# A change to a kernel

A Trainium2 kernel in raw Bass. Each change is traced through the code before it is run; then its result is given, and at the end why.

## The inputs

From the reference program:

~~~python
kernel_name = 'mk_early_fusion_d1_tok_img768_r4_259458'
~~~

The reference program's inputs, by name, type and shape:

~~~text
x: float32 [8, 3, 224, 224]
txt: float32 [8, 128, 192]
L0_tok_w: float32 [192, 768]
L0_tok_b: float32 [192]
L0_tok_cls_token: float32 [1, 1, 192]
L0_tok_pos_embedding: float32 [1, 730, 192]
L0_attn_W1: float32 [192, 384]
L0_attn_b1: float32 [384]
L0_attn_W2: float32 [192, 384]
L0_attn_b2: float32 [384]
L0_attn_conv_w: float32 [384, 1, 4]
L0_attn_conv_b: float32 [384]
L0_attn_Wf: float32 [384, 192]
L0_attn_bf: float32 [192]
L0_attn_A: float32 [384, 16]
L0_attn_WB: float32 [384, 16]
L0_attn_bB: float32 [16]
L0_attn_WC: float32 [384, 16]
L0_attn_bC: float32 [16]
L0_attn_WD: float32 [384, 384]
L0_attn_bD: float32 [384]
L0_attn_Dvec: float32 [384]
L0_ffn_phi: float32 [192, 64, 1]
L0_ffn_scale: float32 [1]
L0_ffn_w1: float32 [64, 192, 768]
L0_ffn_b1: float32 [64, 768]
L0_ffn_w2: float32 [64, 768, 192]
L0_ffn_b2: float32 [64, 192]
~~~

## The kernel

This version passes the check below. Parts that the changes do not touch are left out, as marked.

~~~python
from contextlib import ExitStack
import concourse.bass as bass
from concourse import mybir
F32 = mybir.dt.float32
F32R = mybir.dt.float32r
ALU = mybir.AluOpType
ACT = mybir.ActivationFunctionType
AX = mybir.AxisListType
B = 8
P = 128
D = 192
HALF = D // 2
HID = 384
CT = HID // P
TAPS = 4
GRID = 27
NPATCH = GRID * GRID
NIMG = NPATCH + 1
NTXT = 128
SEQ = NIMG + NTXT
BLOCKS = (GRID + 1) * GRID
CH = 3
TILES = 7
TOK = TILES * P
LASTP = NPATCH - 5 * P
CLS = 5 * P + LASTP
TXT0 = 6 * P
SPLIT = 430
LSPLIT = TOK // 2
EXP = 64
FF = 768
KJ = FF // P
GROUP = 8
NG = EXP // GROUP
PAIRS = GROUP // 2
# ... lines 36 to 41 stand in the diff
SEG = ((0, NIMG), (TXT0, TOK))
def now(x):
    return x() if callable(x) else x
def build(nc, xp, txt, wt, tb, cls, pos, w1, w2, chan, wf, bf, phi, scale, ew1, eb1, ew2, eb2, out):
    with ExitStack() as ctx:
# ... lines 47 to 50 left out
        H = sb("H", [P, B, TILES, D])
        CTt = sb("CTt", [P, B, TOK])
        XT = sb("XT", [P, 2, B, EXP])
        RC = sb("RC", [P, B, TILES])
        ident = sb("ident", [P, P])
# ... lines 56 to 63 stand in the diff
            def take(name, shape, dt=F32):
                size = 4
                for n in shape[1:]:
                    size *= n
                t = nc.alloc_sbuf_tensor_at(name, shape, dt, offset=at[0])
                at[0] += (size + 31) // 32 * 32
# ... lines 70 to 72 left out
        one = arena()
        X = one("X", [P, CH, BLOCKS])
        Wt = one("Wt", [P, CH, 2, D])
        PB = one("PB", [P, 6, D])
        W12 = one("W12", [HALF, 2, 2 * HID])
        CHAN = one("CHAN", [P, CT, TAPS + 3])
        Wf = one("Wf", [P, CT, D])
        BF = one("BF", [P, D])
        PHI = one("PHI", [HALF, 2, EXP])
        PHN = one("PHN", [HALF, 2, 2 * EXP])
# ... lines 83 to 85 left out
        XN = one("XN", [P, TILES, D])
        XN2 = one("XN2", [P, TILES, D])
        XNT = one("XNT", [HALF, 2, SEQ])
        CB, TBb = XN[:, 0, :], XN[:, 1, :]
        ones = XNT[:, 0, 0:HALF]
# ... lines 91 to 97 stand in the diff
        CS = one("CS", [P, TILES, EXP])
        CE = one("CE", [P, TILES, 2 * EXP])
        XS = one("XS", [EXP, 4 * EXP])
        st1 = one("st1", [P, TILES, 6])
# ... lines 102 to 105 left out
        st2 = one("st2", [P, TILES, 6])
# ... lines 107 to 117 left out
        es = one("es", [P, 2])
        esum = one("esum", [P, 1])
        erec = one("erec", [P, 1])
# ... lines 121 to 127 stand in the diff
        HB = two("HB", [P, KJ * EXP])
        HG = two("HG", [P, KJ * EXP])
        HH = two("HH", [P, KJ, GROUP, 2, B], F32R)
# ... lines 131 to 145 stand in the diff
        in_x = sem("in_x")
        pos_ready, cls_ready, zeroed, id_ready, a_pad = (sem(n) for n in ("pos_ready", "cls_ready", "zeroed", "id_ready", "a_pad"))
        phi_sq, phi_sum, phi_root, phi_clip, phi_rec, phi_sc, phi_ready = (sem("phi" + n) for n in "abcdefg")
        emb_done, emb_used = sem("emb_done"), sem("emb_used")
        stats1, mean1, var1, root1, rstd1, norm1 = (sem(n) for n in ("stats1", "mean1", "var1", "root1", "rstd1", "norm1"))
        stats2, mean2, var2, root2, len2, norm2 = (sem(n) for n in ("stats2", "mean2", "var2", "root2", "len2", "norm2"))
        xnt_ready, x2t_ready = sem("xnt_ready"), sem("x2t_ready")
        w_done, w_used, a_ready, g_ready = sem("w_done"), sem("w_used"), sem("a_ready"), sem("g_ready")
        tap_done, conv_done, silu_done, ag_ready = sem("tap_done"), sem("conv_done"), sem("silu_done"), sem("ag_ready")
        bf_added, wf_done, wf_used = sem("bf_added"), sem("wf_done"), sem("wf_used")
        xb_done = [sem("xb_done0"), sem("xb_done1")]
        xb_used = [sem("xb_used0"), sem("xb_used1")]
        le_ready, max_ready, exp_done, pad_done, rec_done, d_ready = (sem(n) for n in ("le_ready", "max_ready", "exp_done", "pad_done", "rec_done", "d_ready"))
# ... lines 159 to 170 stand in the diff
        def hold(eng, held):
            eng.sem_inc(held, 1)
        def load_w1(sp, s, e0):
            dst = stage(s).rearrange("p (k h) -> p k h", k=3)
            sp.dma_start(dst[:, 0:2, :], ew1[bass.ds(e0, 2), 0:P, :].rearrange("e d h -> d e h")).then_inc(staged[s], 16)
            sp.dma_start(dst[0:64, 2, :], ew1[bass.ds(e0, 1), P:D, :].rearrange("e d h -> (e d) h")).then_inc(staged[s], 16)
            sp.dma_start(dst[64:P, 2, :], ew1[bass.ds(e0 + 1, 1), P:D, :].rearrange("e d h -> (e d) h")).then_inc(staged[s], 16)
        def load_w2(sp, s, e0):
            dst = stage(s).rearrange("p (c e n) -> p c e n", c=3, e=2)
            src = ew2[bass.ds(e0, 2), :, :].rearrange("e (p c j) d -> p c e (j d)", c=3, j=2)
            for c in range(3):
                sp.dma_start(dst[:, c, :, :], src[:, c, :, :]).then_inc(staged[s], 16)
        with nc.Block() as block:
            @block.sync
            def _(sp):
                n_const = [0]
                def const(dst, src):
                    sp.dma_start(dst, src).then_inc(in_const, 16)
# ... lines 189 to 195 stand in the diff
                sp.dma_start(PB[:, 0:5, :], pos[1:1 + 5 * P, :].rearrange("(t p) d -> p t d", p=P)).then_inc(in_pos, 16)
                sp.dma_start(PB[0:LASTP, 5, :], pos[1 + 5 * P:NIMG, :]).then_inc(in_pos, 16)
                sp.dma_start(PB[LASTP:LASTP + 1, 5, :], pos[0:1, :]).then_inc(in_pos, 16)
                sp.dma_start(TBb[:, :], tb.unsqueeze(0).broadcast_to([P, D])).then_inc(in_pos, 16)
                sp.dma_start(CB[0:LASTP, :], tb.unsqueeze(0).broadcast_to([LASTP, D])).then_inc(in_pos, 16)
                sp.dma_start(CB[LASTP:LASTP + 1, :], cls).then_inc(in_pos, 16)
# ... lines 202 to 205 left out
                const(Wf[:, :, :], wf.rearrange("(c p) d -> p c d", p=P))
                const(BF[:, :], bf.unsqueeze(0).broadcast_to([P, D]))
                const(PHI[:, :, :], phi.rearrange("(s q) n o -> q s (n o)", s=2))
                const(SC[:, :], scale.unsqueeze(0).broadcast_to([HALF, 1]))
                const(b1T[:, :, :], eb1)
                const(b2e[:, :], eb2)
# ... lines 212 to 218 stand in the diff
            N_CONST = 11 * 16
            @block.gpsimd
            def _(pool):
                nc.gpsimd.memset(H[:, :, 5, :], 0.0).then_inc(zeroed, 1)
                nc.gpsimd.memset(ident[:, :], 0.0).then_inc(id_ready, 1)
                nc.gpsimd.memset(A[:, :, 0:TAPS - 1], 0.0).then_inc(a_pad, 1)
                nc.gpsimd.memset(AG[:, :, CLS + 1:TXT0], 0.0).then_inc(a_pad, 1)
                pool.wait_ge(id_ready, 1)
                nc.gpsimd.affine_select(out=ident[:, :], in_=ident[:, :], compare_op=ALU.not_equal, fill=1.0,
                                        base=0, pattern=[[-1, P]], channel_multiplier=1).then_inc(id_ready, 1)
                nc.gpsimd.memset(ones[:, :], 1.0).then_inc(id_ready, 1)
                pool.wait_ge(in_const, N_CONST)
                def add_bf(b):
                    pool.wait_ge(norm1, b * TILES + TILES)
                    h = H[:, bass.ds(b, 1), :, :].rearrange("p o t d -> p (o t) d")
                    nc.gpsimd.tensor_tensor(h, h, BF[:, :].unsqueeze(1).broadcast_to([P, TILES, D]), ALU.add).then_inc(bf_added, 1)
                def gate(b):
                    wait(pool, pad_done, b * 1)
                    for c in range(CT):
# ... lines 238 to 276 stand in the diff
                                at = s * 256 + (t % 2) * P
                                mm = nc.tensor.transpose(bank(X_BANK + j)[0:HALF, at:at + P], src[:, t, s * HALF:(s + 1) * HALF], ident[:, :])
                        mm.then_inc(xb_done[j], 1)
                def mixer_in(b, first, last):
                    pe.wait_ge(xnt_ready, b * 5 + 5)
                    for i in range(first, last):
                        c, half = i // 2, i % 2
                        lo, hi = (0, SPLIT) if half == 0 else (SPLIT, SEQ)
                        wait(pe, w_used, b * 12 + (i - 1))
                        for s in range(2):
                            mm = nc.tensor.matmul(bank(W_BANK + i % 2)[:, 0:hi - lo], W12[:, s, c * P:(c + 1) * P], XNT[:, s, lo:hi],
                                                  start=(s == 0), stop=(s == 1))
                        mm.then_inc(w_done, 1)
# ... lines 290 to 337 stand in the diff
                for s in range(2):
# ... lines 339 to 376 stand in the diff
                        elif q == 2:
                            nc.scalar.activation(XNT[:, :, 513:NIMG], src[:, :, 0:P + LASTP], ACT.Identity).then_inc(xnt_ready, 1)
                            nc.scalar.activation(XNT[:, :, 0:1], src[:, :, P + LASTP:P + LASTP + 1], ACT.Identity).then_inc(xnt_ready, 1)
                        else:
# ... lines 381 to 390 stand in the diff
                        nc.scalar.activation(A[:, c, TAPS - 1 + lo:TAPS - 1 + hi], bank(W_BANK + i % 2)[:, 0:hi - lo], ACT.Identity,
# ... lines 392 to 399 stand in the diff
                    for c in range(CT):
                        bias = CHAN[:, c, TAPS + 2:TAPS + 3]
                        act.wait_ge(w_done, b * 12 + (6 + 2 * c + 1))
                        src = bank(W_BANK)
                        nc.scalar.activation(AG[:, c, CLS:CLS + 1], src[:, 0:1], ACT.Silu, bias=bias)
                        nc.scalar.activation(AG[:, c, 0:SPLIT - 1], src[:, 1:SPLIT], ACT.Silu, bias=bias).then_inc(w_used, 1)
                        act.wait_ge(w_done, b * 12 + (6 + 2 * c + 2))
                        src = bank(W_BANK + 1)
                        nc.scalar.activation(AG[:, c, SPLIT - 1:NPATCH], src[:, 0:NIMG - SPLIT], ACT.Silu, bias=bias)
# ... lines 409 to 449 stand in the diff
                act.wait_ge(in_const, N_CONST)
                act.wait_ge(phi_sum, 1)
                nc.scalar.activation(pn[:, :], bank(W_BANK)[0:HALF, 0:EXP], ACT.Sqrt).then_inc(phi_root, 1)
# ... lines 453 to 489 stand in the diff
                        nc.vector.bn_aggr(mv1[:, t, :], st1[:, t, :]).then_inc(mean1, 1)
                    dve.wait_ge(mean1, b * TILES + TILES)
                    nc.vector.tensor_scalar(ve1[:, :], mv1[:, :, 1], EPS_LN, None, ALU.add).then_inc(var1, 1)
                    dve.wait_ge(root1, b + 1)
                    nc.vector.reciprocal(rs1[:, :], sd1[:, :]).then_inc(rstd1, 1)
                    dve.wait_ge(rstd1, b + 1)
                    for t in range(TILES):
                        nc.vector.tensor_scalar(XN[:, t, :], row(b, t), mv1[:, t, 0:1], rs1[:, t:t + 1], ALU.subtract, ALU.mult).then_inc(norm1, 1)
# ... lines 498 to 505 stand in the diff
                            mm = nc.vector.scalar_tensor_tensor(out=cv, in0=A[:, c, k:k + SEQ], scalar=CHAN[:, c, k:k + 1], in1=cv, op0=ALU.mult, op1=ALU.add)
# ... lines 507 to 522 stand in the diff
                        nc.vector.bn_aggr(mv2[:, t, :], st2[:, t, :]).then_inc(mean2, 1)
                    dve.wait_ge(mean2, b * TILES + TILES)
                    nc.vector.tensor_scalar(ve2[:, 0, :], mv2[:, :, 1], EPS_LN, None, ALU.add).then_inc(var2, 1)
                    nc.vector.tensor_scalar(ve2[:, 1, :], mv2[:, :, 1], float(D), None, ALU.mult).then_inc(var2, 1)
                    dve.wait_ge(root2, b + 1)
                    nc.vector.reciprocal(rs2[:, :], sd2[:, 0, :]).then_inc(len2, 1)
                    dve.wait_ge(len2, b * 5 + 1)
                    nc.vector.tensor_tensor(nr2[:, :], sd2[:, 1, :], rs2[:, :], ALU.mult).then_inc(len2, 1)
                    dve.wait_ge(len2, b * 5 + 2)
                    nc.vector.tensor_scalar(nq2[:, :], nr2[:, :], EPS_L2, None, ALU.max).then_inc(len2, 1)
                    dve.wait_ge(len2, b * 5 + 3)
                    nc.vector.reciprocal(ri2[:, :], nq2[:, :]).then_inc(len2, 1)
                    dve.wait_ge(len2, b * 5 + 4)
                    nc.vector.tensor_tensor(sc2[:, :], rs2[:, :], ri2[:, :], ALU.mult).then_inc(len2, 1)
# ... lines 537 to 579 stand in the diff
                dve.wait_ge(in_const, N_CONST)
                nc.vector.tensor_tensor(PSQ[:, :, :], PHI[:, :, :], PHI[:, :, :], ALU.mult).then_inc(phi_sq, 1)
# ... lines 582 to 588 left out
                for s in range(2):
                    nc.vector.tensor_tensor(PHN[:, s, :].rearrange("p (r n) -> p r n", r=2), PHI[:, s, :].unsqueeze(1).broadcast_to([HALF, 2, EXP]),
                                            pr[:, :].unsqueeze(1).broadcast_to([HALF, 2, EXP]), ALU.mult).then_inc(phi_ready, 1)
                dve.wait_ge(pos_ready, 2)
                dve.wait_ge(in_cls, 16)
                norm_in(0)
# ... lines 595 to 616 stand in the diff
        ys_ready, sel_ready = sem("ys_ready"), sem("sel_ready")
        ys_sent = [sem(f"ys_sent{p}") for p in range(PAIRS)]
        yb_ready, o_done, o_ready, stored = sem("yb_ready"), sem("o_done"), sem("o_ready"), sem("stored")
        def unit_w1(g, p):
            return p if isinstance(g, int) and g == 0 else g * 8 + (2 * p - 4)
# ... lines 622 to 631 left out
        with nc.Block() as block:
            @block.sync
            def _(sp):
                def load(g, p, second):
                    k = unit_w2(g, p) if second else unit_w1(g, p)
                    wait(sp, w_spent, k * 3 - 21)
                    if second:
# ... lines 639 to 644 stand in the diff
                with sp.Fori(2, NG) as g:
                    for p in range(PAIRS):
                        load(g, p, False)
                        load(g, p, True)
                for p in range(PAIRS):
# ... lines 650 to 887 left out
~~~

## The check

Each version is built for the chip and then run in the instruction-level simulator with its race detector on. The run must end, and the outputs must be finite and agree with the reference within bounds. A version can fail by a data race, a semaphore race, a deadlock, NaN or inf, wrong values, a read of memory that it has not written, or a refusal by the build. The simulator fills memory that was never written with NaN and refuses most reads of bytes that still belong to an earlier tile.

## Change 1, to the kernel above

~~~diff
--- before.py
+++ after.py
@@ -36,6 +36,7 @@
 UNIT = 3 * FF
 CHUNK = UNIT // 3
 SLOTS = 8
+EARLY = 3
 HIS = 6
 EPS_LN = 1e-5
 EPS_L2 = 1e-12
@@ -56,8 +57,8 @@
         b1T = sb("b1T", [P, EXP, KJ])
         b2e = sb("b2e", [EXP, D])
         stage_lo_at = (now(nc.sbuf_base) + 31) // 32 * 32
-        stage_lo = nc.alloc_sbuf_tensor_at("stage_lo", [P, 4, UNIT], F32, offset=stage_lo_at)
-        base = stage_lo_at + 4 * UNIT * 4
+        stage_lo = nc.alloc_sbuf_tensor_at("stage_lo", [P, EARLY, UNIT], F32, offset=stage_lo_at)
+        base = stage_lo_at + EARLY * UNIT * 4
         end = now(nc.sbuf_usable_end)
         def arena():
             at = [base]
@@ -91,7 +92,7 @@
         X2T = one("X2T", [HALF, 2, TOK])
         PSQ = X2T[:, :, 0:EXP]
         A = one("A", [P, CT, TAPS - 1 + SEQ])
-        CV = one("CV", [P, 2, SEQ])
+        CV = one("CV", [P, CT, SEQ])
         AG = one("AG", [P, CT, TOK])
         LE = one("LE", [P, TOK])
         DT = one("DT", [P, TILES, EXP])
@@ -121,7 +122,7 @@
         rmx = one("rmx", [P, TILES])
         rsm = one("rsm", [P, TILES])
         two = arena()
-        stage_hi = two("stage_hi", [P, 4, UNIT])
+        stage_hi = two("stage_hi", [P, SLOTS - EARLY, UNIT])
         WH = two("WH", [P, HIS, CHUNK], F32R)
         XPD = two("XPD", [P, 12 * P + 416], F32R)
         HS = two("HS", [P, FF])
@@ -131,15 +132,19 @@
         SEL = two("SEL", [P, 96])
         YS = two("YS", [P, PAIRS, 2 * D])
         YB = two("YB", [P, B, D])
-        low_lo = nc.alloc_sbuf_tensor_at("low_lo", [P, 4, UNIT], F32R, offset=stage_lo_at)
-        low_hi = nc.alloc_sbuf_tensor_at("low_hi", [P, 4, UNIT], F32R, offset=base)
+        low_lo = nc.alloc_sbuf_tensor_at("low_lo", [P, EARLY, UNIT], F32R, offset=stage_lo_at)
+        low_hi = nc.alloc_sbuf_tensor_at("low_hi", [P, SLOTS - EARLY, UNIT], F32R, offset=base)
         def stage(s):
-            return stage_lo[:, s, :] if s < 4 else stage_hi[:, s - 4, :]
+            return stage_lo[:, s, :] if s < EARLY else stage_hi[:, s - EARLY, :]
         def low(s):
-            return low_lo[:, s, :] if s < 4 else low_hi[:, s - 4, :]
+            return low_lo[:, s, :] if s < EARLY else low_hi[:, s - EARLY, :]
         PS = ctx.enter_context(nc.psum_tensor("PS", [P, 8, 512], F32))
         def bank(i):
             return PS[:, i, :]
+        def slot(first, t):
+            return PS[:, first + t // 2 % 2, (t % 2) * 256:(t % 2) * 256 + D]
+        def both(first, q):
+            return PS[:, first + q % 2, :].rearrange("p (t n) -> p t n", t=2)[:, :, 0:D]
         W_BANK, E_BANK, F_BANK, X_BANK = 0, 2, 4, 6
         H_BANK, T_BANK, Y_BANK, O_BANK = 0, 2, 4, 6
         in_const, in_pos, in_cls = sem("in_const"), sem("in_pos"), sem("in_cls")
@@ -159,12 +164,17 @@
         rmax_done, dt_ready, cs_ready, ce_ready, rsum_done, xs_ready = (sem(n) for n in ("rmax_done", "dt_ready", "cs_ready", "ce_ready", "rsum_done", "xs_ready"))
         staged = [sem(f"staged{s}") for s in range(SLOTS)]
         held_pe, held_dve, held_pool = sem("held_pe"), sem("held_dve"), sem("held_pool")
-        def uses_c(b):
-            return 0 if isinstance(b, int) and b == 0 else b * 8 - 6
-        def uses_e1(b):
-            return b * 8 + (2 if isinstance(b, int) and b == B - 1 else 4)
-        def uses_e2(b):
-            return b * 8 + (5 if isinstance(b, int) and b == B - 1 else 7)
+        PER_STEP = (9, 7)
+        def uses(s, j):
+            if isinstance(s, int) and s == B:
+                return 4 + PER_STEP[j] * (B - 1) - 2
+            return s * PER_STEP[j] + (4 - PER_STEP[j])
+        def uses_norm1(b, j):
+            if isinstance(b, int) and b < 2:
+                return 2 * b
+            return uses(b - 1, j) + (6 - j)
+        def uses_inputs(s):
+            return uses(s, 0) + (8 if not isinstance(s, int) or s < B - 1 else 6)
         def wait(eng, s, n):
             if not isinstance(n, int) or n > 0:
                 eng.wait_ge(s, n)
@@ -189,7 +199,7 @@
                     n_const[0] += 1
                 def load_x(b):
                     if not (isinstance(b, int) and b == 0):
-                        sp.wait_ge(emb_done, b * 6)
+                        sp.wait_ge(emb_done, b * 3)
                     sp.dma_start(X[:, :, :], xp[bass.ds(b, 1), :, :, :].rearrange("o p c n -> (o p) c n")).then_inc(in_x, 16)
                 load_x(0)
                 const(Wt[:, :, :, :], wt)
@@ -212,7 +222,7 @@
                 sp.wait_ge(pos_ready, 2)
                 sp.wait_ge(zeroed, 1)
                 sp.dma_start(H[LASTP:LASTP + 1, :, 5, :], PB[LASTP:LASTP + 1, 5, :].unsqueeze(1).broadcast_to([1, B, D])).then_inc(in_cls, 16)
-                for p in range(PAIRS):
+                for p in range(EARLY):
                     load_w1(sp, p, 2 * p)
                 with sp.Fori(1, B) as b:
                     load_x(b)
@@ -238,39 +248,42 @@
                         pool.wait_ge(silu_done, b * CT + c + 1)
                         pool.wait_ge(g_ready, b * CT + c + 1)
                         for dst, src in ((slice(0, NPATCH), slice(1, NIMG)), (slice(CLS, CLS + 1), slice(0, 1)), (slice(TXT0, TOK), slice(NIMG, SEQ))):
-                            nc.gpsimd.tensor_tensor(AG[:, c, dst], AG[:, c, dst], CV[:, c % 2, src], ALU.mult).then_inc(ag_ready, 1)
-                def zero_pad(b, after):
-                    if after:
-                        pool.wait_ge(bf_added, b + 2)
-                    else:
-                        pool.wait_ge(ag_ready, b * 9 + 9)
-                    pool.wait_ge(le_ready, b * 2 + 2)
+                            nc.gpsimd.tensor_tensor(AG[:, c, dst], AG[:, c, dst], CV[:, c, src], ALU.mult).then_inc(ag_ready, 1)
+                def zero_pad(s):
+                    pool.wait_ge(ag_ready, s * 9)
+                    wait(pool, bf_added, B if isinstance(s, int) and s >= B - 1 else s + 1)
+                    pool.wait_ge(le_ready, s * 2)
                     hold(pool, held_pool)
                     nc.gpsimd.memset(LE[EXP:P, CLS + 1:TXT0], 0.0).then_inc(pad_done, 1)
                 add_bf(0)
-                with pool.Fori(0, B - 1) as b:
+                gate(0)
+                add_bf(1)
+                with pool.Fori(1, B - 1) as b:
+                    zero_pad(b)
                     gate(b)
                     add_bf(b + 1)
-                    zero_pad(b, True)
+                zero_pad(B - 1)
                 gate(B - 1)
-                zero_pad(B - 1, False)
+                zero_pad(B)
             @block.tensor
             def _(pe):
                 def embed(b):
                     pe.wait_ge(in_x, b * 16 + 16)
                     for t in range(6):
                         m = P if t < 5 else LASTP
-                        wait(pe, emb_used, b * 6 + (t - 1))
+                        if t % 2 == 0:
+                            wait(pe, emb_used, b * 3 + t // 4)
                         for c in range(CH):
                             for r in range(2):
                                 at = r * GRID + t * P
-                                mm = nc.tensor.matmul(bank(E_BANK + t % 2)[0:m, 0:D], X[:, c, at:at + m], Wt[:, c, r, :],
+                                mm = nc.tensor.matmul(slot(E_BANK, t)[0:m], X[:, c, at:at + m], Wt[:, c, r, :],
                                                       start=(c + r == 0), stop=(c == CH - 1 and r == 1))
-                        mm.then_inc(emb_done, 1)
+                        if t % 2:
+                            mm.then_inc(emb_done, 1)
                 def transposes(src, normed, count, n0):
                     for q in range(4):
                         j = q % 2
-                        wait(pe, xb_used[j], n0 + q // 2)
+                        wait(pe, xb_used[j], n0[j] + q // 2)
                         for t in range(2 * q, min(2 * q + 2, TILES)):
                             pe.wait_ge(normed, count + t + 1)
                             for s in range(2):
@@ -290,48 +303,56 @@
                 def mixer_out(b):
                     pe.wait_ge(ag_ready, b * 9 + 9)
                     for t in range(TILES):
-                        wait(pe, wf_used, b * TILES + (t if t == 0 else t - 1))
+                        if t % 2 == 0:
+                            wait(pe, wf_used, b * 4 + (t // 2 - 1))
                         for c in range(CT):
-                            mm = nc.tensor.matmul(bank(F_BANK + t % 2)[:, 0:D], AG[:, c, t * P:(t + 1) * P], Wf[:, c, :],
+                            mm = nc.tensor.matmul(slot(F_BANK, t), AG[:, c, t * P:(t + 1) * P], Wf[:, c, :],
                                                   start=(c == 0), stop=(c == CT - 1))
-                        mm.then_inc(wf_done, 1)
-                def logits(b):
-                    n0 = uses_e1(b)
-                    transposes(XN2, norm2, b * TILES, n0)
-                    pe.wait_ge(x2t_ready, b * 4 + 4)
+                        if t % 2 or t == TILES - 1:
+                            mm.then_inc(wf_done, 1)
+                def norm2_rows(s):
+                    transposes(XN2, norm2, s * TILES - TILES, (uses(s, 0), uses(s, 1)))
+                def logits(s):
+                    pe.wait_ge(x2t_ready, s * 4)
                     for j in range(2):
-                        pe.wait_ge(xb_used[j], n0 + 2)
-                        for s in range(2):
-                            mm = nc.tensor.matmul(bank(X_BANK + j)[:, 0:LSPLIT], PHN[:, s, :], X2T[:, s, j * LSPLIT:(j + 1) * LSPLIT],
-                                                  start=(s == 0), stop=(s == 1))
+                        pe.wait_ge(xb_used[j], uses(s, j) + 2)
+                        for h in range(2):
+                            mm = nc.tensor.matmul(bank(X_BANK + j)[:, 0:LSPLIT], PHN[:, h, :], X2T[:, h, j * LSPLIT:(j + 1) * LSPLIT],
+                                                  start=(h == 0), stop=(h == 1))
                         mm.then_inc(xb_done[j], 1)
-                def softmax_rows(b):
-                    n0 = uses_e2(b)
-                    pe.wait_ge(d_ready, b + 1)
-                    for j in range(2):
-                        pe.wait_ge(xb_used[j], n0)
-                        for t in range(4 * j, min(4 * j + 4, TILES)):
-                            mm = nc.tensor.transpose(bank(X_BANK + j)[:, (t % 4) * P:(t % 4 + 1) * P], LE[:, t * P:(t + 1) * P], ident[:, :])
+                def logit_rows(s):
+                    pe.wait_ge(le_ready, s * 2)
+                    pe.wait_ge(xb_used[0], uses(s, 0) + 3)
+                    hold(pe, held_pe)
+                    for t in range(TILES):
+                        mm = nc.tensor.transpose(bank(X_BANK)[:, t * EXP:(t + 1) * EXP], LE[0:EXP, t * P:(t + 1) * P], ident[0:EXP, 0:EXP])
+                    mm.then_inc(xb_done[0], 1)
+                def softmax_turns(s):
+                    pe.wait_ge(d_ready, s * 1)
+                    pe.wait_ge(xb_used[1], uses(s, 1) + 3)
+                    hold(pe, held_pe)
+                    for t in range(TILES):
+                        mm = nc.tensor.transpose(bank(X_BANK + 1)[:, t * EXP:(t + 1) * EXP], LE[EXP:P, t * P:(t + 1) * P], ident[EXP:P, EXP:P])
+                    mm.then_inc(xb_done[1], 1)
+                    pe.wait_ge(ce_ready, s * 1)
+                    for j, tiles in ((0, range(0, 4)), (1, range(4, TILES))):
+                        pe.wait_ge(xb_used[j], uses(s, j) + 4)
+                        for t in tiles:
+                            mm = nc.tensor.transpose(bank(X_BANK + j)[:, (t % 4) * P:(t % 4 + 1) * P], CE[:, t, :], ident[:, :])
                         mm.then_inc(xb_done[j], 1)
-                def dispatch(b):
-                    n0 = uses_e2(b)
-                    pe.wait_ge(dt_ready, b * 2 + 2)
-                    pe.wait_ge(xb_used[0], n0 + 1)
+                def inputs(s):
+                    pe.wait_ge(dt_ready, s * 1)
+                    pe.wait_ge(xb_used[0], uses(s, 0) + 5)
                     for t in range(TILES):
                         mm = nc.tensor.matmul(bank(X_BANK)[0:EXP, 0:D], DT[:, t, :], XN2[:, t, :], start=(t == 0), stop=(t == TILES - 1))
                     mm.then_inc(xb_done[0], 1)
-                    pe.wait_ge(ce_ready, b + 1)
-                    for j, tiles, n in ((1, range(0, 4), n0 + 1), (0, range(4, TILES), n0 + 2)):
-                        pe.wait_ge(xb_used[j], n)
-                        for t in tiles:
-                            mm = nc.tensor.transpose(bank(X_BANK + j)[:, (t % 4) * P:(t % 4 + 1) * P], CE[:, t, :], ident[:, :])
-                        mm.then_inc(xb_done[j], 1)
-                    pe.wait_ge(xs_ready, b * 2 + 2)
-                    pe.wait_ge(xb_used[1], n0 + 2)
+                def inputs_turn(s):
+                    pe.wait_ge(xs_ready, s * 2)
+                    pe.wait_ge(xb_used[0], uses_inputs(s))
                     hold(pe, held_pe)
-                    for s in range(2):
-                        mm = nc.tensor.transpose(bank(X_BANK + 1)[:, s * EXP:(s + 1) * EXP], XS[:, s * P:(s + 1) * P], ident[0:EXP, 0:EXP])
-                    mm.then_inc(xb_done[1], 1)
+                    for h in range(2):
+                        mm = nc.tensor.transpose(bank(X_BANK)[:, h * EXP:(h + 1) * EXP], XS[:, h * P:(h + 1) * P], ident[0:EXP, 0:EXP])
+                    mm.then_inc(xb_done[0], 1)
                 pe.wait_ge(in_const, N_CONST)
                 pe.wait_ge(id_ready, 3)
                 pe.wait_ge(phi_sq, 1)
@@ -339,38 +360,50 @@
                     mm = nc.tensor.matmul(bank(W_BANK)[0:HALF, 0:EXP], ones[:, :], PSQ[:, s, :], start=(s == 0), stop=(s == 1))
                 mm.then_inc(phi_sum, 1)
                 embed(0)
-                transposes(XN, norm1, 0, 0)
+                transposes(XN, norm1, 0, (0, 0))
                 pe.wait_ge(phi_root, 1)
                 pe.wait_ge(phi_ready, 2)
                 def step(b, before, after):
-                    mixer_in(b, 0, 6)
-                    if before:
-                        softmax_rows(b - 1)
+                    mixer_in(b, 0, 2)
+                    if before:
+                        norm2_rows(b)
+                    mixer_in(b, 2, 4)
+                    if before:
+                        logits(b)
+                    mixer_in(b, 4, 6)
+                    if before:
+                        logit_rows(b)
                     mixer_in(b, 6, 12)
                     if before:
-                        dispatch(b - 1)
+                        softmax_turns(b)
                     if after:
                         embed(b + 1)
                     mixer_out(b)
+                    if before:
+                        inputs(b)
                     if after:
-                        transposes(XN, norm1, b * TILES + TILES, uses_c(b + 1))
-                    logits(b)
+                        transposes(XN, norm1, b * TILES + TILES, (uses_norm1(b + 1, 0), uses_norm1(b + 1, 1)))
+                    if before:
+                        inputs_turn(b)
                 step(0, False, True)
                 with pe.Fori(1, B - 1) as b:
                     step(b, True, True)
                 step(B - 1, True, False)
-                softmax_rows(B - 1)
-                dispatch(B - 1)
+                norm2_rows(B)
+                logits(B)
+                logit_rows(B)
+                softmax_turns(B)
+                inputs(B)
+                inputs_turn(B)
             @block.scalar
             def _(act):
                 def root1_(b):
                     act.wait_ge(var1, b + 1)
                     nc.scalar.activation(sd1[:, :], ve1[:, :], ACT.Sqrt).then_inc(root1, 1)
                 def keep_xnt(b):
-                    n0 = uses_c(b)
                     for q in range(4):
                         j = q % 2
-                        act.wait_ge(xb_done[j], n0 + (q // 2 + 1))
+                        act.wait_ge(xb_done[j], uses_norm1(b, j) + (q // 2 + 1))
                         src = bank(X_BANK + j)[0:HALF, :].rearrange("p (s n) -> p s n", s=2)
                         if q < 2:
                             nc.scalar.activation(XNT[:, :, 1 + q * 256:1 + (q + 1) * 256], src, ACT.Identity).then_inc(xnt_ready, 1)
@@ -381,10 +414,11 @@
                             nc.scalar.activation(XNT[:, :, NIMG:SEQ], src[:, :, 0:P], ACT.Identity).then_inc(xnt_ready, 1)
                         act.wait_ge(xnt_ready, b * 5 + (q + 1 if q < 2 else q + 2))
                         act.sem_inc(xb_used[j], 1)
-                def keep_a(b):
-                    act.wait_ge(a_pad, 2)
-                    wait(act, conv_done, b * CT)
-                    for i in range(6):
+                def keep_a(b, first, last):
+                    if first == 0:
+                        act.wait_ge(a_pad, 2)
+                        wait(act, conv_done, b * CT)
+                    for i in range(first, last):
                         c, half = i // 2, i % 2
                         lo, hi = (0, SPLIT) if half == 0 else (SPLIT, SEQ)
                         act.wait_ge(w_done, b * 12 + (i + 1))
@@ -392,8 +426,8 @@
                                              bias=CHAN[:, c, TAPS + 1:TAPS + 2]).then_inc(a_ready, 1)
                         act.wait_ge(a_ready, b * 6 + (i + 1))
                         act.sem_inc(w_used, 1)
-                def combine_exp(b):
-                    act.wait_ge(cs_ready, b * 2 + 2)
+                def combine_exp(s):
+                    act.wait_ge(cs_ready, s * 1)
                     nc.scalar.activation(CE[:, :, :].rearrange("p t (r n) -> p t r n", r=2),
                                          CS[:, :, :].unsqueeze(2).broadcast_to([P, TILES, 2, EXP]), ACT.Exp).then_inc(ce_ready, 1)
                 def keep_g(b):
@@ -409,41 +443,41 @@
                         nc.scalar.activation(AG[:, c, TXT0:TOK], src[:, NIMG - SPLIT:SEQ - SPLIT], ACT.Silu, bias=bias).then_inc(w_used, 1)
                         act.wait_ge(w_used, b * 12 + (6 + 2 * c + 2))
                         act.sem_inc(g_ready, 1)
+                def silu_conv(b):
                     for c in range(CT):
                         act.wait_ge(conv_done, b * CT + (c + 1))
-                        nc.scalar.activation(CV[:, c % 2, :], CV[:, c % 2, :], ACT.Silu, bias=CHAN[:, c, TAPS:TAPS + 1]).then_inc(silu_done, 1)
-                def keep_dispatch(b):
-                    n0 = uses_e2(b)
-                    act.wait_ge(xb_done[0], n0 + 2)
+                        nc.scalar.activation(CV[:, c, :], CV[:, c, :], ACT.Silu, bias=CHAN[:, c, TAPS:TAPS + 1]).then_inc(silu_done, 1)
+                def keep_combine(s):
+                    for j, lo, hi in ((0, 0, 4 * P), (1, 4 * P, TOK)):
+                        act.wait_ge(xb_done[j], uses(s, j) + 5)
+                        nc.scalar.activation(CTt[:, bass.ds(s - 1, 1), lo:hi].rearrange("p o n -> p (o n)"), bank(X_BANK + j)[:, 0:hi - lo],
+                                             ACT.Identity).then_inc(xb_used[j], 1)
+                def keep_inputs(s):
+                    act.wait_ge(xb_done[0], uses(s, 0) + 6)
                     nc.scalar.activation(XS[:, 0:D], bank(X_BANK)[0:EXP, 0:D], ACT.Identity).then_inc(xs_ready, 1)
                     nc.scalar.activation(XS[:, D:4 * EXP], bank(X_BANK)[0:EXP, P:D], ACT.Identity).then_inc(xs_ready, 1)
-                    act.wait_ge(xs_ready, b * 2 + 2)
+                    act.wait_ge(xs_ready, s * 2)
                     act.sem_inc(xb_used[0], 1)
-                    for j, lo, hi, n in ((1, 0, 4 * P, n0 + 2), (0, 4 * P, TOK, n0 + 3)):
-                        act.wait_ge(xb_done[j], n)
-                        nc.scalar.activation(CTt[:, bass.ds(b, 1), lo:hi].rearrange("p o n -> p (o n)"), bank(X_BANK + j)[:, 0:hi - lo],
-                                             ACT.Identity).then_inc(xb_used[j], 1)
                 def root2_(b):
                     act.wait_ge(var2, b * 2 + 2)
                     nc.scalar.activation(sd2[:, :, :], ve2[:, :, :], ACT.Sqrt).then_inc(root2, 1)
-                def keep_x2t(b):
-                    n0 = uses_e1(b)
+                def keep_x2t(s):
                     for q in range(4):
                         j = q % 2
                         cols = 256 if q < 3 else P
-                        act.wait_ge(xb_done[j], n0 + (q // 2 + 1))
+                        act.wait_ge(xb_done[j], uses(s, j) + (q // 2 + 1))
                         src = bank(X_BANK + j)[0:HALF, :].rearrange("p (s n) -> p s n", s=2)[:, :, 0:cols]
                         nc.scalar.activation(X2T[:, :, q * 256:q * 256 + cols], src, ACT.Identity).then_inc(x2t_ready, 1)
-                        act.wait_ge(x2t_ready, b * 4 + (q + 1))
+                        act.wait_ge(x2t_ready, s * 4 + (q - 3))
                         act.sem_inc(xb_used[j], 1)
-                def dispatch_exp(b):
-                    n0 = uses_e1(b)
+                def keep_logits(s):
                     for j in range(2):
-                        act.wait_ge(xb_done[j], n0 + 3)
+                        act.wait_ge(xb_done[j], uses(s, j) + 3)
                         nc.scalar.activation(LE[:, j * LSPLIT:(j + 1) * LSPLIT], bank(X_BANK + j)[:, 0:LSPLIT], ACT.Identity).then_inc(le_ready, 1)
-                        act.wait_ge(le_ready, b * 2 + (j + 1))
+                        act.wait_ge(le_ready, s * 2 + (j - 1))
                         act.sem_inc(xb_used[j], 1)
-                    act.wait_ge(max_ready, b * 4 + 4)
+                def dispatch_exp(s):
+                    act.wait_ge(max_ready, s * 4)
                     for i, (lo, hi) in enumerate(SEG):
                         nc.scalar.activation(LE[EXP:P, lo:hi], LE[EXP:P, lo:hi], ACT.Exp, bias=nmx[EXP:P, :],
                                              accum_out=es[EXP:P, i:i + 1]).then_inc(exp_done, 1)
@@ -453,37 +487,59 @@
                 root1_(0)
                 keep_xnt(0)
                 def step(b, before, after):
-                    keep_a(b)
-                    if before:
-                        combine_exp(b - 1)
+                    keep_a(b, 0, 2)
+                    if before:
+                        keep_x2t(b)
+                    keep_a(b, 2, 4)
+                    if before:
+                        keep_logits(b)
+                    keep_a(b, 4, 6)
+                    if before:
+                        dispatch_exp(b)
+                        combine_exp(b)
                     keep_g(b)
-                    if before:
-                        keep_dispatch(b - 1)
+                    silu_conv(b)
+                    if before:
+                        keep_combine(b)
                     if after:
                         root1_(b + 1)
+                    root2_(b)
+                    if before:
+                        keep_inputs(b)
+                    if after:
                         keep_xnt(b + 1)
-                    root2_(b)
-                    keep_x2t(b)
-                    dispatch_exp(b)
                 step(0, False, True)
                 with act.Fori(1, B - 1) as b:
                     step(b, True, True)
                 step(B - 1, True, False)
-                combine_exp(B - 1)
-                keep_dispatch(B - 1)
+                keep_x2t(B)
+                keep_logits(B)
+                dispatch_exp(B)
+                combine_exp(B)
+                keep_combine(B)
+                keep_inputs(B)
             @block.vector
             def _(dve):
                 def row(b, t):
                     return H[:, bass.ds(b, 1), t, :].rearrange("p o d -> p (o d)")
+                def rows(b, q):
+                    return H[:, bass.ds(b, 1), 2 * q:2 * q + 2, :].rearrange("p o t d -> p (o t) d")
                 def norm_in(b):
-                    for t in range(6):
-                        m = P if t < 5 else LASTP
-                        dve.wait_ge(emb_done, b * 6 + (t + 1))
-                        nc.vector.tensor_tensor(row(b, t)[0:m], bank(E_BANK + t % 2)[0:m, 0:D], PB[0:m, t, :], ALU.add).then_inc(emb_used, 1)
-                    dve.wait_ge(emb_used, b * 6 + 6)
+                    def stats(*tiles):
+                        for t in tiles:
+                            nc.vector.bn_stats(st1[:, t, :], row(b, t)).then_inc(stats1, 1)
+                    for q in range(3):
+                        wait(dve, emb_used, b * 3 + q)
+                        dve.wait_ge(emb_done, b * 3 + (q + 1))
+                        if q < 2:
+                            nc.vector.tensor_tensor(rows(b, q), both(E_BANK, q), PB[:, 2 * q:2 * q + 2, :], ALU.add).then_inc(emb_used, 1)
+                        else:
+                            nc.vector.tensor_tensor(row(b, 4), slot(E_BANK, 4), PB[:, 4, :], ALU.add)
+                            nc.vector.tensor_tensor(row(b, 5)[0:LASTP], slot(E_BANK, 5)[0:LASTP], PB[0:LASTP, 5, :], ALU.add).then_inc(emb_used, 1)
+                        stats(*((6,), (0, 1), (2, 3))[q])
+                    dve.wait_ge(emb_used, b * 3 + 3)
                     hold(dve, held_dve)
-                    for t in range(TILES):
-                        nc.vector.bn_stats(st1[:, t, :], row(b, t)).then_inc(stats1, 1)
+                    stats(4, 5)
                     dve.wait_ge(stats1, b * TILES + TILES)
                     hold(dve, held_dve)
                     for t in range(TILES):
@@ -498,8 +554,8 @@
                 def conv(b, channels):
                     for c in channels:
                         dve.wait_ge(a_ready, b * 6 + (2 * c + 2))
-                        wait(dve, ag_ready, b * 9 + (3 if c == 2 else 0))
-                        cv = CV[:, c % 2, :]
+                        wait(dve, ag_ready, b * 9 + (3 * c - 6))
+                        cv = CV[:, c, :]
                         nc.vector.tensor_scalar(cv, A[:, c, 0:SEQ], CHAN[:, c, 0:1], None, ALU.mult).then_inc(tap_done, 1)
                         for k in range(1, TAPS):
                             dve.wait_ge(tap_done, b * 9 + (3 * c + k))
@@ -507,16 +563,21 @@
                             mm.then_inc(tap_done if k < TAPS - 1 else conv_done, 1)
                 def norm_mid(b):
                     dve.wait_ge(bf_added, b + 1)
-                    for t in range(TILES):
-                        if t > 0:
-                            dve.wait_ge(wf_used, b * TILES + t)
-                        dve.wait_ge(wf_done, b * TILES + (t + 1))
-                        nc.vector.tensor_tensor(row(b, t), bank(F_BANK + t % 2)[:, 0:D], row(b, t), ALU.add).then_inc(wf_used, 1)
-                        if t > 0:
-                            nc.vector.bn_stats(st2[:, t - 1, :], row(b, t - 1)).then_inc(stats2, 1)
-                    dve.wait_ge(wf_used, b * TILES + TILES)
+                    def stats(*tiles):
+                        for t in tiles:
+                            nc.vector.bn_stats(st2[:, t, :], row(b, t)).then_inc(stats2, 1)
+                    for q in range(4):
+                        wait(dve, wf_used, b * 4 + q)
+                        dve.wait_ge(wf_done, b * 4 + (q + 1))
+                        if q < 3:
+                            nc.vector.tensor_tensor(rows(b, q), both(F_BANK, q), rows(b, q), ALU.add).then_inc(wf_used, 1)
+                        else:
+                            nc.vector.tensor_tensor(row(b, 6), slot(F_BANK, 6), row(b, 6), ALU.add).then_inc(wf_used, 1)
+                        if q > 0:
+                            stats(2 * q - 2, 2 * q - 1)
+                    dve.wait_ge(wf_used, b * 4 + 4)
                     hold(dve, held_dve)
-                    nc.vector.bn_stats(st2[:, TILES - 1, :], row(b, TILES - 1)).then_inc(stats2, 1)
+                    stats(6)
                     dve.wait_ge(stats2, b * TILES + TILES)
                     hold(dve, held_dve)
                     for t in range(TILES):
@@ -537,43 +598,44 @@
                     dve.wait_ge(len2, b * 5 + 5)
                     for t in range(TILES):
                         nc.vector.tensor_scalar(XN2[:, t, :], row(b, t), mv2[:, t, 0:1], sc2[:, t:t + 1], ALU.subtract, ALU.mult).then_inc(norm2, 1)
-                def dispatch_max(b):
-                    dve.wait_ge(le_ready, b * 2 + 2)
+                def dispatch_max(s):
+                    dve.wait_ge(le_ready, s * 2)
                     for i, (lo, hi) in enumerate(SEG):
                         nc.vector.reduce_max(mx2[EXP:P, i:i + 1], LE[EXP:P, lo:hi], AX.X).then_inc(max_ready, 1)
-                    dve.wait_ge(max_ready, b * 4 + 2)
+                    dve.wait_ge(max_ready, s * 4 - 2)
                     nc.vector.tensor_tensor(mxa[EXP:P, :], mx2[EXP:P, 0:1], mx2[EXP:P, 1:2], ALU.max).then_inc(max_ready, 1)
-                    dve.wait_ge(max_ready, b * 4 + 3)
+                    dve.wait_ge(max_ready, s * 4 - 1)
                     nc.vector.tensor_scalar(nmx[EXP:P, :], mxa[EXP:P, :], -1.0, None, ALU.mult).then_inc(max_ready, 1)
-                    dve.wait_ge(exp_done, b * 2 + 2)
+                def dispatch_scale(s):
+                    dve.wait_ge(exp_done, s * 2)
                     nc.vector.tensor_tensor(esum[EXP:P, :], es[EXP:P, 0:1], es[EXP:P, 1:2], ALU.add).then_inc(rec_done, 1)
-                    dve.wait_ge(rec_done, b * 2 + 1)
+                    dve.wait_ge(rec_done, s * 2 - 1)
                     nc.vector.reciprocal(erec[EXP:P, :], esum[EXP:P, :]).then_inc(rec_done, 1)
-                    dve.wait_ge(rec_done, b * 2 + 2)
-                    dve.wait_ge(pad_done, b + 1)
+                    dve.wait_ge(rec_done, s * 2)
+                    dve.wait_ge(pad_done, s * 1)
                     nc.vector.tensor_scalar(LE[EXP:P, :], LE[EXP:P, :], erec[EXP:P, :], None, ALU.mult).then_inc(d_ready, 1)
-                def combine_max(b):
-                    n0 = uses_e2(b)
-                    for j, (lo, hi) in enumerate(((0, 4), (4, TILES))):
-                        dve.wait_ge(xb_done[j], n0 + 1)
-                        src = bank(X_BANK + j)[:, 0:(hi - lo) * P].rearrange("p (t n) -> p t n", n=P)
-                        nc.vector.reduce_max(rmx[:, lo:hi], src[:, :, 0:EXP], AX.X).then_inc(rmax_done, 1)
-                        nc.vector.tensor_copy(DT[:, lo:hi, :], src[:, :, EXP:P]).then_inc(dt_ready, 1)
-                        dve.wait_ge(rmax_done, b * 2 + (j + 1))
-                        nc.vector.tensor_tensor(CS[:, lo:hi, :], src[:, :, 0:EXP], rmx[:, lo:hi].unsqueeze(2).broadcast_to([P, hi - lo, EXP]),
-                                                ALU.subtract).then_inc(cs_ready, 1)
-                        dve.wait_ge(cs_ready, b * 2 + (j + 1))
-                        dve.sem_inc(xb_used[j], 1)
-                def combine_sum(b):
-                    dve.wait_ge(ce_ready, b + 1)
+                def combine_max(s):
+                    dve.wait_ge(xb_done[0], uses(s, 0) + 4)
+                    src = bank(X_BANK)[:, 0:TILES * EXP].rearrange("p (t n) -> p t n", n=EXP)
+                    nc.vector.reduce_max(rmx[:, :], src, AX.X).then_inc(rmax_done, 1)
+                    dve.wait_ge(rmax_done, s * 1)
+                    nc.vector.tensor_tensor(CS[:, :, :], src, rmx[:, :].unsqueeze(2).broadcast_to([P, TILES, EXP]), ALU.subtract).then_inc(cs_ready, 1)
+                    dve.wait_ge(cs_ready, s * 1)
+                    dve.sem_inc(xb_used[0], 1)
+                def combine_sum(s):
+                    dve.wait_ge(ce_ready, s * 1)
                     nc.vector.reduce_sum(rsm[:, :], CE[:, :, 0:EXP], AX.X).then_inc(rsum_done, 1)
-                    dve.wait_ge(rsum_done, b * 2 + 1)
-                    nc.vector.reciprocal(RC[:, bass.ds(b, 1), :].rearrange("p o t -> p (o t)"), rsm[:, :]).then_inc(rsum_done, 1)
-                def keep_xt(b):
-                    n0 = uses_e2(b)
-                    dve.wait_ge(xb_done[1], n0 + 3)
-                    nc.vector.tensor_copy(XT[:, :, bass.ds(b, 1), :].rearrange("p s o n -> p s (o n)"),
-                                          bank(X_BANK + 1)[:, 0:2 * EXP].rearrange("p (s n) -> p s n", s=2)).then_inc(xb_used[1], 1)
+                    dve.wait_ge(rsum_done, s * 2 - 1)
+                    nc.vector.reciprocal(RC[:, bass.ds(s - 1, 1), :].rearrange("p o t -> p (o t)"), rsm[:, :]).then_inc(rsum_done, 1)
+                def keep_dispatch(s):
+                    dve.wait_ge(xb_done[1], uses(s, 1) + 4)
+                    nc.vector.tensor_copy(DT[:, :, :], bank(X_BANK + 1)[:, 0:TILES * EXP].rearrange("p (t n) -> p t n", n=EXP)).then_inc(dt_ready, 1)
+                    dve.wait_ge(dt_ready, s * 1)
+                    dve.sem_inc(xb_used[1], 1)
+                def keep_xt(s):
+                    dve.wait_ge(xb_done[0], uses_inputs(s) + 1)
+                    nc.vector.tensor_copy(XT[:, :, bass.ds(s - 1, 1), :].rearrange("p h o n -> p h (o n)"),
+                                          bank(X_BANK)[:, 0:2 * EXP].rearrange("p (h n) -> p h n", h=2)).then_inc(xb_used[0], 1)
                 dve.wait_ge(in_pos, 6 * 16)
                 nc.vector.tensor_tensor(PB[:, 0:5, :], PB[:, 0:5, :], TBb[:, :].unsqueeze(1).broadcast_to([P, 5, D]), ALU.add).then_inc(pos_ready, 1)
                 nc.vector.tensor_tensor(PB[0:LASTP + 1, 5, :], PB[0:LASTP + 1, 5, :], CB[0:LASTP + 1, :], ALU.add).then_inc(pos_ready, 1)
@@ -595,22 +657,28 @@
                 def step(b, before, after):
                     conv(b, (0, 1))
                     if before:
-                        combine_max(b - 1)
+                        dispatch_max(b)
+                        combine_max(b)
                     conv(b, (2,))
                     if before:
-                        combine_sum(b - 1)
-                        keep_xt(b - 1)
+                        dispatch_scale(b)
+                        combine_sum(b)
+                        keep_dispatch(b)
                     if after:
                         norm_in(b + 1)
                     norm_mid(b)
-                    dispatch_max(b)
+                    if before:
+                        keep_xt(b)
                 step(0, False, True)
                 with dve.Fori(1, B - 1) as b:
                     step(b, True, True)
                 step(B - 1, True, False)
-                combine_max(B - 1)
-                combine_sum(B - 1)
-                keep_xt(B - 1)
+                dispatch_max(B)
+                combine_max(B)
+                dispatch_scale(B)
+                combine_sum(B)
+                keep_dispatch(B)
+                keep_xt(B)
         hi_done, lo_done, w_spent = sem("hi_done"), sem("lo_done"), sem("w_spent")
         xpd_zero, xp_hi, xp_ready = sem("xpd_zero"), sem("xp_hi"), sem("xp_ready")
         hs_ready, t_done, hb_ready, hg_ready, hh_hi, hh_ready = (sem(n) for n in ("hs_ready", "t_done", "hb_ready", "hg_ready", "hh_hi", "hh_ready"))
@@ -639,6 +707,8 @@
                         load_w2(sp, slot_w2(g, p), g * GROUP + (2 * p - GROUP))
                     else:
                         load_w1(sp, slot_w1(g, p), g * GROUP + 2 * p)
+                for p in range(EARLY, PAIRS):
+                    load(0, p, False)
                 for p in range(PAIRS):
                     load(1, p, False)
                     load(1, p, True)
~~~

### Trace

1. The hunks, in order.
 - `EARLY = 3`: `stage_lo` has 3 units, `stage_hi` has 5, and `base` drops by 9216 bytes.
 - `CV` grows to `CT` channels, +3432 bytes in the first arena.
 - `slot` and `both` put two 192-column tiles in one bank.
 - `uses`, `uses_norm1` and `uses_inputs` give new counts for `xb_done`/`xb_used`.
 - SP: `emb_done` counts 3 per batch, and three early weight loads.
 - Pool: `zero_pad` moves before `gate`.
 - PE: paired `embed` and `mixer_out`. The router of batch b-1 (`norm2_rows`, `logits`, `logit_rows`, `softmax_turns`, `inputs`, `inputs_turn`) is spread over step b.
 - ACT: `keep_a` is split and the router functions are reordered.
 - DVE: paired additions, split router functions, `keep_dispatch`, `keep_xt` last.
 - Second block: loads for `range(EARLY, PAIRS)`.

2. Space and staging. The first arena starts 9216 bytes lower and holds 3432 more, so it ends lower. The second gains one 9216-byte unit from the same lower base, so its end is unchanged. Unit 3 would overlap the first arena if loaded early, but the early loop stops at p=2 and `load(0, p, False)` for p=3 stands in the second block. Its wait value is 3*3-21, negative, so no wait is emitted. This closes.

3. X bank counts. Batch 0's norm1 transposes take both banks to 2, and batch 1's to 4.
 - Step 1, bank 6: `norm2_rows` to 6, `logits` 7, `logit_rows` 8, combine 9, `inputs` 10, norm1 12, `inputs_turn` 13.
 - Step 1, bank 7: 6, 7, `softmax_turns` 8, combine 9, norm1 11.
 - `uses(2, 0)` = 13 and `uses(2, 1)` = 11, which agree.
 - `uses_norm1(2, j)` gives 10 and 9; `uses_inputs(1)` gives 12. Both agree.
 - Step 7 starts at 58 and 46, lacks norm1, and ends at 65 and 51. `uses(8, j)` gives 4+63-2 = 65 and 4+49-2 = 51. The counts close.

4. Paired banks. For `embed`, the pairs go to banks 2, 3, 2. The waits `b * 3 + t // 4` are 3b, 3b, 3b+1, so the third pair waits for the first pair's evacuation. For `mixer_out`, pairs go to 4, 5, 4, 5 with waits 4b-1, 4b, 4b+1, 4b+2. At b=1 the first wait is 3, which covers the previous third pair. The second tile's `start` clears the bank's written bits, but by the Trainium skill's PSUM page it does not clear data, and the first tile's accumulation has finished. No value is lost.

5. Could the new order deadlock? At b=1 `keep_x2t` waits for `norm2_rows`, whose norm2 values come from the preceding DVE step. `conv(b, (0, 1))` needs `a_ready` 4 of that step, supplied after `keep_x2t`. `dispatch_max` then gets `le_ready` from `keep_logits`, and `combine_max` gets `logit_rows`. `conv(2)` gets `a_ready` 6 before ACT stops in `dispatch_exp`, whose `max_ready` is already issued. `dispatch_scale` gets `pad_done` from `zero_pad`, which waits for `ag_ready` 9, `bf_added` 2 and `le_ready` 2, all earlier. The PE then gets `d_ready`, `ce_ready` and the bank releases. `mixer_out` gets `gate(1)`, and `inputs` gets `keep_combine`. No cycle appears.

6. Reuse of `LE`, `CV` and `DT`. The next `keep_logits` follows a PE `logits` placed after the old softmax turns. Convolution channel c waits for `b * 9 + (3 * c - 6)`: at b=1 these are 3, 6, 9, the three gate increments per channel. `DT` for the next batch is copied only after later PE turns, which follow the old `inputs` matmuls. These close.

7. Reuse of `XN2`: is the old batch read before it is overwritten? The reader is `nc.tensor.matmul(bank(X_BANK)[0:EXP, 0:D], DT[:, t, :], XN2[:, t, :], ...)` in `inputs(b)`. On PE it now follows `mixer_out(b)`. At b=1 it reads batch 0's rows. The writer is `nc.vector.tensor_scalar(XN2[:, t, :], row(b, t), ...)` at the end of `norm_mid(1)`, which writes batch 1's rows to the same bytes; `XN2` has a single buffer.

8. Waits before that write. `norm_mid(1)` waits for:
 - `bf_added` 2, from Pool;
 - `wf_done` 5 to 8, from `mixer_out(1)`, whose last matmul precedes the first `inputs(1)` matmul;
 - `wf_used`, `stats2`, `mean2` and `len2`, raised by DVE itself;
 - `root2` 2, from ACT.

 ACT runs `root2_(b)` and only then `keep_inputs(b)`, whose wait on `xb_done[0]` would witness the matmuls. So `root2` 2 carries nothing about `inputs(1)`. The operations before it, `keep_combine` and `root1_`, also precede `inputs` in dependence.

9. Could another edge cover it? DVE's own wait on the later PE work is in `keep_xt(b)`, which runs after `norm_mid(b)`. `dt_ready` orders DVE before PE, the wrong direction. In the old order `dispatch(b - 1)` stood before `mixer_out(b)`, so `wf_done` covered the matmuls that read `XN2`; the move removed that cover. The printed `norm_mid` is complete from `bf_added` to the norm2 loop, so no left-out line can hold the wait. The Trainium skill's overview says engines are independent and synchronise only through semaphores, so the likely lead of seven short matmuls over the statistics chain orders nothing.

10. Remaining places. `logit_rows` and `softmax_turns` use matching identity blocks at partitions 0 and 64. `XS` is rewritten only after the next step's `inputs`, later on PE than the old `inputs_turn`. `X2T` is rewritten only after later PE transposes. `keep_xt` writes `XT` at batch `s - 1`, and the tail uses index 7. No earlier failure appears.

11. Weighing: the sizes, counts and dependence order close. The write of `XN2` in `norm_mid(b)` against PE's read in `inputs(b)` has no ordering edge in steps 1 to 7, on every schedule. Values may well come out right by timing, but the detector should report two unordered accesses to SBUF, first at step 1. The forecast is a data race.

Verdict before the run: it fails with a data race (chance of passing: 6 in 100).

### Result

The version failed with a data race.

~~~text
RaceCondition: Single-core race (core 0)
WRITE(XN2_63) without proper synchronization with prior op READ(XN2_63) which is PE instruction #268, but this WRITE is only synchronized with PE instructions through #267.
Prior Instruction I-717 :  PE Matmult wait:S[xb_used0]>=R[PE_tmp_484] out=[dt.float32@PS_set+3072:[[4096, 64], [1, 192]]] in=[dt.float32@XN2_63_set:[[1344, 128], [1, 192]], dt.float32@DT_70_set:[[448, 128], [1, 64]]] start_tensor_calc=True stop_tensor_calc=False tile_size=(128, 64) tile_position=(0, 0) 
Current Instruction I-1965 : DVE TensorScalarPtr wait:S[len2]>=R[DVE_tmp_1962] out=[dt.float32@XN2_63_set:[[1344, 128], [1, 192]]] in=[dt.float32@H_set:R[DVE_tmp_1866][[10752, 128], [1, 192]], dt.float32@mv2_80_set:[[14, 128], [1, 1]], dt.float32@sc2_87_set:[[7, 128], [1, 1]]] op0=AluOpType.subtract reverse0=False op1=AluOpType.mult reverse1=False apply_transpose=False is_tensor_scalar_addr=False is_scalar_tensor_tensor=False is_tensor_tensor_scan=False negate_second_output=False  update:S[norm2]++1
~~~

## Trying a fix

Steps 7 to 9 found this fault. `XN2_63` is read by I-717, PE #268, the first matmul of `inputs(b)`; I-1965 is the norm2 write in `norm_mid(b)`, ordered on PE only through #267. The repair must supply a DVE wait on the increment that ends `inputs(b)`.

~~~diff
--- before.py
+++ after.py
@@ -597,4 +597,6 @@
                     nc.vector.tensor_tensor(sc2[:, :], rs2[:, :], ri2[:, :], ALU.mult).then_inc(len2, 1)
                     dve.wait_ge(len2, b * 5 + 5)
+                    if not (isinstance(b, int) and b == 0):
+                        dve.wait_ge(xb_done[0], uses(b, 0) + 6)
                     for t in range(TILES):
                         nc.vector.tensor_scalar(XN2[:, t, :], row(b, t), mv2[:, t, 0:1], sc2[:, t:t + 1], ALU.subtract, ALU.mult).then_inc(norm2, 1)
~~~

`inputs(b)` raises `xb_done[0]` to `uses(b, 0) + 6`: 10 at step 1 and 64 at step 7. Batch 0 has no earlier reader. The matmuls need `dt_ready`, `wf_used` and `keep_combine`, none of which depends on the delayed norm2 write, so no cycle forms. The next norm1 transposes follow the counted increments through `keep_inputs`, so the count should not race. The remaining risk is a second fault that the first one hid. Chance of passing: 87 in 100.

The patched version passed the check.

The run confirms that this wait clears the reported race and that no further failure shows in the simulator; the patched version was not run on a chip. The patch cures the fault and keeps the whole change. It gives up only the overlap of the norm2 writes with the `inputs` matmuls: the first write waits for the last matmul, because `inputs(b)` raises `xb_done[0]` only there. The word "must" in the plan of the repair is too strict: a DVE wait on a later increment that follows those matmuls, such as the one on `xb_used[0]` in `keep_inputs(b)`, would order the write too, and a second buffer for `XN2` is another way.

## Why change 1 failed

The deciding rule, that engines run independently and only semaphores order them, comes from the Trainium skill's overview. In the passing kernel `dispatch(b - 1)` preceded `mixer_out(b)`, so the `wf_done` waits covered the read of `XN2`. A chip has the same unguarded overwrite and could mix two batches; whether its timing would show it is not run.

The trace in hindsight. The forecast of a data race was right, with the reported pair. Steps 7 to 9 decided it and hold.

Recounting step 3 gives the same values: 10 after `inputs` at b=1 on bank 6, and 65 and 51 at the end of step 7.

One figure is slightly off: `take` rounds each size up to 32 bytes, so `CV` adds 3424 bytes to the first arena, not the 3432 of steps 1 and 2. The arena still ends lower.

The patched version's pass, with only this wait added, supports the closings on space, counts, deadlock and the other buffers in the simulator.

To carry over. When a reader is moved later on its engine's queue, past the instruction whose semaphore used to cover it, check that each later write of that buffer is still ordered after the reader's new place, for example by a wait on an increment attached to the reader or to a later compute instruction of its engine, directly or through a chain of waits on other engines.
